# Zero fill of the last two Householder rows in pairs_dram, and new v_stored counts in the tridiagonal phase

A Trainium2 kernel in raw Bass, reviewed for correctness before it was run.

## The reference

~~~python
import numpy as np
import jax
import jax.numpy as jnp
def _softmax(x, axis=-1):
    return jax.nn.softmax(x, axis=axis)
def _gelu(x):
    return jax.nn.gelu(x, approximate=True)
def _silu(x):
    return jax.nn.silu(x)
def _sigmoid(x):
    return jax.nn.sigmoid(x)
def _layernorm(x, axis=-1, eps=1e-05):
    m = jnp.mean(x, axis=axis, keepdims=True)
    v = jnp.var(x, axis=axis, keepdims=True)
    return (x - m) / jnp.sqrt(v + eps)
def _scatter_add(tgt, idx, src, axis=0):
    return tgt.at[idx].add(src)
def _segment_sum(src, seg, n):
    return jax.ops.segment_sum(src, seg, n)
kernel_name = 'mk_adj_resnorm_d4_adj_r2_af9d91'
def setup_inputs(seed: int=0):
    np.random.seed(seed)
    _w = jnp.asarray
    def _rec_inputs():
        import jax
        import jax.numpy as jnp
        _gk = jax.random.key(seed)
        x = 7.22e-05 + 1 * jax.random.normal(jax.random.fold_in(_gk, 1), (64, 128, 128), jnp.float32)
        _a = jax.random.bernoulli(jax.random.fold_in(_gk, 2), 0.0625, (64, 128, 128))
        _a = jnp.logical_or(_a, jnp.swapaxes(_a, -1, -2))
        _a = jnp.logical_or(_a, jnp.eye(128, dtype=bool))
        _af = _a.astype(jnp.float32)
        _af = _af * jax.random.uniform(jax.random.fold_in(_gk, 3), (64, 128, 128), jnp.float32, 0.05, 1)
        adj = _af
        return (x, adj)
    x, adj = _rec_inputs()
    def _L0_gnn_setup():
        import jax, jax.numpy as jnp
        import numpy as np
        B, K, H = (32, 512, 128)
        LN_EPS = 1e-05
        def layer_norm(x, gamma, beta):
            mu = jnp.mean(x, axis=-1, keepdims=True)
            var = jnp.mean(jnp.square(x - mu), axis=-1, keepdims=True)
            return (x - mu) * jax.lax.rsqrt(var + LN_EPS) * gamma + beta
        key = jax.random.key(seed)
        k1, k2, k3, k4 = jax.random.split(key, 4)
        x = jax.random.normal(k1, (B, K, H), dtype=jnp.float32)
        adj = jax.random.uniform(k2, (B, K, K), dtype=jnp.float32)
        s = 1.0 / np.sqrt(H)
        W_rel = jax.random.normal(k3, (H, H), dtype=jnp.float32) * s
        b_rel = jnp.zeros((H,), dtype=jnp.float32)
        W_root = jax.random.normal(k4, (H, H), dtype=jnp.float32) * s
        ln_gamma = jnp.ones((H,), dtype=jnp.float32)
        ln_beta = jnp.zeros((H,), dtype=jnp.float32)
        return {'x': x, 'adj': adj, 'W_rel': W_rel, 'b_rel': b_rel, 'W_root': W_root, 'ln_gamma': ln_gamma, 'ln_beta': ln_beta}
    _L0_gnn_all = _L0_gnn_setup()
    _L0_gnn_in = {k: v for k, v in _L0_gnn_all.items() if k in ('W_rel', 'b_rel', 'W_root', 'ln_gamma', 'ln_beta')}
    del _L0_gnn_all
    def _L1_gnn_setup():
        import jax, jax.numpy as jnp
        import numpy as np
        from jax import lax
        DIM = 128
        EPS = 1e-05
        def _bn(h, g, b, m, v):
            scale = g / jnp.sqrt(v + EPS)
            return h * scale[None, :, None] + (b - m * scale)[None, :, None]
        def _conv1d(h, w, pad):
            return lax.conv_general_dilated(h, w, window_strides=(1,), padding=[(pad, pad)], dimension_numbers=('NCH', 'OIH', 'NCH'))
        key = jax.random.key(seed)
        ks = jax.random.split(key, 16)
        bs, n, d = (16, 1024, DIM)
        s = 0.05
        return {'x': jax.random.normal(ks[0], (bs, n, d), jnp.float32), 'mask': jnp.ones((bs, n, n), jnp.float32), 'w_se': jax.random.normal(ks[1], (3, d), jnp.float32) * s, 'b_se': jnp.zeros((3,), jnp.float32), 'conv1_w': jax.random.normal(ks[2], (d, d, 1), jnp.float32) * s, 'bn1_g': jnp.ones((d,), jnp.float32), 'bn1_b': jnp.zeros((d,), jnp.float32), 'bn1_m': jnp.zeros((d,), jnp.float32), 'bn1_v': jnp.ones((d,), jnp.float32), 'conv2_w': jax.random.normal(ks[3], (d, d, 17), jnp.float32) * s, 'bn2_g': jnp.ones((d,), jnp.float32), 'bn2_b': jnp.zeros((d,), jnp.float32), 'bn2_m': jnp.zeros((d,), jnp.float32), 'bn2_v': jnp.ones((d,), jnp.float32), 'w_msg': jax.random.normal(ks[4], (d, d), jnp.float32) * s, 'b_msg': jnp.zeros((d,), jnp.float32), 'w_ih': jax.random.normal(ks[5], (3 * d, 2 * d), jnp.float32) * s, 'b_ih': jnp.zeros((3 * d,), jnp.float32), 'w_hh': jax.random.normal(ks[6], (3 * d, d), jnp.float32) * s, 'b_hh': jnp.zeros((3 * d,), jnp.float32)}
    _L1_gnn_all = _L1_gnn_setup()
    _L1_gnn_in = {k: v for k, v in _L1_gnn_all.items() if k in ('w_se', 'b_se', 'conv1_w', 'bn1_g', 'bn1_b', 'bn1_m', 'bn1_v', 'conv2_w', 'bn2_g', 'bn2_b', 'bn2_m', 'bn2_v', 'w_msg', 'b_msg', 'w_ih', 'b_ih', 'w_hh', 'b_hh')}
    del _L1_gnn_all
    def _L2_gnn_setup():
        import jax, jax.numpy as jnp
        import numpy as np
        B, N, IN_DIM, HIDDEN, OUT_DIM = (32, 512, 128, 256, 128)
        key = jax.random.key(seed)
        k1, k2, k3, k4 = jax.random.split(key, 4)
        features = jax.random.normal(k1, (B, N, IN_DIM), dtype=jnp.float32)
        A = jax.random.uniform(k2, (B, N, N), dtype=jnp.float32)
        A = 0.5 * (A + jnp.swapaxes(A, -1, -2))
        lim0 = np.sqrt(6.0 / (IN_DIM + HIDDEN))
        lim1 = np.sqrt(6.0 / (HIDDEN + OUT_DIM))
        W0 = jax.random.uniform(k3, (HIDDEN, IN_DIM), minval=-lim0, maxval=lim0, dtype=jnp.float32)
        b0 = jnp.zeros((HIDDEN,), dtype=jnp.float32)
        W1 = jax.random.uniform(k4, (OUT_DIM, HIDDEN), minval=-lim1, maxval=lim1, dtype=jnp.float32)
        b1 = jnp.zeros((OUT_DIM,), dtype=jnp.float32)
        return {'features': features, 'A': A, 'W0': W0, 'b0': b0, 'W1': W1, 'b1': b1}
    _L2_gnn_all = _L2_gnn_setup()
    _L2_gnn_in = {k: v for k, v in _L2_gnn_all.items() if k in ('W0', 'b0', 'W1', 'b1')}
    del _L2_gnn_all
    def _L3_gnn_setup():
        import jax, jax.numpy as jnp
        import numpy as np
        D_IN = 128
        D_HID = 256
        key = jax.random.key(seed)
        k1, k2, k3, k4, k5, k6 = jax.random.split(key, 6)
        x = jax.random.normal(k1, (8, 2048, D_IN), dtype=jnp.float32)
        adj = jax.random.uniform(k2, (8, 2048, 2048), dtype=jnp.float32)
        s1 = 1.0 / np.sqrt(D_IN)
        s2 = 1.0 / np.sqrt(D_HID)
        W1 = jax.random.uniform(k3, (D_IN, D_HID), dtype=jnp.float32, minval=-s1, maxval=s1)
        b1 = jax.random.uniform(k4, (D_HID,), dtype=jnp.float32, minval=-s1, maxval=s1)
        W2 = jax.random.uniform(k5, (D_HID, D_IN), dtype=jnp.float32, minval=-s2, maxval=s2)
        b2 = jax.random.uniform(k6, (D_IN,), dtype=jnp.float32, minval=-s2, maxval=s2)
        eps = jnp.zeros((1,), dtype=jnp.float32)
        return {'x': x, 'adj': adj, 'eps': eps, 'W1': W1, 'b1': b1, 'W2': W2, 'b2': b2}
    _L3_gnn_all = _L3_gnn_setup()
    _L3_gnn_in = {k: v for k, v in _L3_gnn_all.items() if k in ('eps', 'W1', 'b1', 'W2', 'b2')}
    del _L3_gnn_all
    return {'x': x, 'adj': adj, 'L0_gnn_W_rel': _L0_gnn_in['W_rel'], 'L0_gnn_b_rel': _L0_gnn_in['b_rel'], 'L0_gnn_W_root': _L0_gnn_in['W_root'], 'L0_gnn_ln_gamma': _L0_gnn_in['ln_gamma'], 'L0_gnn_ln_beta': _L0_gnn_in['ln_beta'], 'L1_gnn_w_se': _L1_gnn_in['w_se'], 'L1_gnn_b_se': _L1_gnn_in['b_se'], 'L1_gnn_conv1_w': _L1_gnn_in['conv1_w'], 'L1_gnn_bn1_g': _L1_gnn_in['bn1_g'], 'L1_gnn_bn1_b': _L1_gnn_in['bn1_b'], 'L1_gnn_bn1_m': _L1_gnn_in['bn1_m'], 'L1_gnn_bn1_v': _L1_gnn_in['bn1_v'], 'L1_gnn_conv2_w': _L1_gnn_in['conv2_w'], 'L1_gnn_bn2_g': _L1_gnn_in['bn2_g'], 'L1_gnn_bn2_b': _L1_gnn_in['bn2_b'], 'L1_gnn_bn2_m': _L1_gnn_in['bn2_m'], 'L1_gnn_bn2_v': _L1_gnn_in['bn2_v'], 'L1_gnn_w_msg': _L1_gnn_in['w_msg'], 'L1_gnn_b_msg': _L1_gnn_in['b_msg'], 'L1_gnn_w_ih': _L1_gnn_in['w_ih'], 'L1_gnn_b_ih': _L1_gnn_in['b_ih'], 'L1_gnn_w_hh': _L1_gnn_in['w_hh'], 'L1_gnn_b_hh': _L1_gnn_in['b_hh'], 'L2_gnn_W0': _L2_gnn_in['W0'], 'L2_gnn_b0': _L2_gnn_in['b0'], 'L2_gnn_W1': _L2_gnn_in['W1'], 'L2_gnn_b1': _L2_gnn_in['b1'], 'L3_gnn_eps': _L3_gnn_in['eps'], 'L3_gnn_W1': _L3_gnn_in['W1'], 'L3_gnn_b1': _L3_gnn_in['b1'], 'L3_gnn_W2': _L3_gnn_in['W2'], 'L3_gnn_b2': _L3_gnn_in['b2']}
def reference(x, adj, L0_gnn_W_rel, L0_gnn_b_rel, L0_gnn_W_root, L0_gnn_ln_gamma, L0_gnn_ln_beta, L1_gnn_w_se, L1_gnn_b_se, L1_gnn_conv1_w, L1_gnn_bn1_g, L1_gnn_bn1_b, L1_gnn_bn1_m, L1_gnn_bn1_v, L1_gnn_conv2_w, L1_gnn_bn2_g, L1_gnn_bn2_b, L1_gnn_bn2_m, L1_gnn_bn2_v, L1_gnn_w_msg, L1_gnn_b_msg, L1_gnn_w_ih, L1_gnn_b_ih, L1_gnn_w_hh, L1_gnn_b_hh, L2_gnn_W0, L2_gnn_b0, L2_gnn_W1, L2_gnn_b1, L3_gnn_eps, L3_gnn_W1, L3_gnn_b1, L3_gnn_W2, L3_gnn_b2):
    import jax
    import jax.numpy as jnp
    def _L0_gnn_ref(x, adj, W_rel, b_rel, W_root, ln_gamma, ln_beta):
        import jax, jax.numpy as jnp
        import numpy as np
        B, K, H = (32, 512, 128)
        LN_EPS = 1e-05
        def layer_norm(x, gamma, beta):
            mu = jnp.mean(x, axis=-1, keepdims=True)
            var = jnp.mean(jnp.square(x - mu), axis=-1, keepdims=True)
            return (x - mu) * jax.lax.rsqrt(var + LN_EPS) * gamma + beta
        h = layer_norm(x, ln_gamma, ln_beta)
        agg = jnp.einsum('bij,bjh->bih', adj, h)
        conv = jnp.einsum('bkh,ho->bko', agg, W_rel) + b_rel + jnp.einsum('bkh,ho->bko', h, W_root)
        return x + jax.nn.relu(conv)
    def _L1_gnn_ref(x, mask, w_se, b_se, conv1_w, bn1_g, bn1_b, bn1_m, bn1_v, conv2_w, bn2_g, bn2_b, bn2_m, bn2_v, w_msg, b_msg, w_ih, b_ih, w_hh, b_hh):
        import jax, jax.numpy as jnp
        import numpy as np
        from jax import lax
        DIM = 128
        EPS = 1e-05
        def _bn(h, g, b, m, v):
            scale = g / jnp.sqrt(v + EPS)
            return h * scale[None, :, None] + (b - m * scale)[None, :, None]
        def _conv1d(h, w, pad):
            return lax.conv_general_dilated(h, w, window_strides=(1,), padding=[(pad, pad)], dimension_numbers=('NCH', 'OIH', 'NCH'))
        d = x.shape[-1]
        xc = jnp.transpose(x, (0, 2, 1))
        h = _bn(_conv1d(xc, conv1_w, 0), bn1_g, bn1_b, bn1_m, bn1_v)
        h = jax.nn.relu(h)
        h = _bn(_conv1d(h, conv2_w, 8), bn2_g, bn2_b, bn2_m, bn2_v)
        x_conv = jnp.transpose(jax.nn.relu(h + xc), (0, 2, 1))
        s = x @ w_se.T + b_se
        sq = jnp.sum(s * s, axis=-1)
        dist = sq[:, :, None] + sq[:, None, :] - 2.0 * jnp.einsum('bnd,bmd->bnm', s, s)
        A = jnp.exp(-dist) * mask
        msg = jax.nn.relu(x @ w_msg.T + b_msg)
        x_nmp = jnp.einsum('bnm,bmd->bnd', A, msg)
        x_in = jnp.concatenate([x_conv, x_nmp], axis=-1)
        gi = x_in @ w_ih.T + b_ih
        gh = x @ w_hh.T + b_hh
        gi_r, gi_z, gi_n = (gi[..., :d], gi[..., d:2 * d], gi[..., 2 * d:])
        gh_r, gh_z, gh_n = (gh[..., :d], gh[..., d:2 * d], gh[..., 2 * d:])
        r = jax.nn.sigmoid(gi_r + gh_r)
        z = jax.nn.sigmoid(gi_z + gh_z)
        nn_ = jnp.tanh(gi_n + r * gh_n)
        return (1.0 - z) * nn_ + z * x
    def _L2_gnn_ref(features, A, W0, b0, W1, b1):
        import jax, jax.numpy as jnp
        import numpy as np
        B, N, IN_DIM, HIDDEN, OUT_DIM = (32, 512, 128, 256, 128)
        deg = jnp.sum(A, axis=-1)
        d_isqrt = jax.lax.rsqrt(deg)
        n = A.shape[-1]
        Lap = deg[..., :, None] * jnp.eye(n, dtype=A.dtype) - A
        Lap_norm = d_isqrt[..., :, None] * Lap * d_isqrt[..., None, :]
        _, U = jnp.linalg.eigh(Lap_norm)
        agg = jnp.einsum('bmn,bmd->bnd', U, features)
        h = jax.nn.relu(jnp.einsum('bnd,hd->bnh', agg, W0) + b0)
        out = jnp.einsum('bnh,oh->bno', h, W1) + b1
        ret = jnp.einsum('bnm,bmo->bno', U, out)
        return ret
    def _L3_gnn_ref(x, adj, eps, W1, b1, W2, b2):
        import jax, jax.numpy as jnp
        import numpy as np
        D_IN = 128
        D_HID = 256
        aggregated = jnp.einsum('bnm,bmd->bnd', adj, x)
        h = (1.0 + eps) * x + aggregated
        h = jax.nn.relu(h @ W1 + b1)
        return h @ W2 + b2
    x = _layernorm(x + _L0_gnn_ref(x, adj, L0_gnn_W_rel, L0_gnn_b_rel, L0_gnn_W_root, L0_gnn_ln_gamma, L0_gnn_ln_beta), axis=-1)
    x = _layernorm(x + _L1_gnn_ref(x, adj, L1_gnn_w_se, L1_gnn_b_se, L1_gnn_conv1_w, L1_gnn_bn1_g, L1_gnn_bn1_b, L1_gnn_bn1_m, L1_gnn_bn1_v, L1_gnn_conv2_w, L1_gnn_bn2_g, L1_gnn_bn2_b, L1_gnn_bn2_m, L1_gnn_bn2_v, L1_gnn_w_msg, L1_gnn_b_msg, L1_gnn_w_ih, L1_gnn_b_ih, L1_gnn_w_hh, L1_gnn_b_hh), axis=-1)
    x = _layernorm(x + _L2_gnn_ref(x, adj, L2_gnn_W0, L2_gnn_b0, L2_gnn_W1, L2_gnn_b1), axis=-1)
    x = _layernorm(x + _L3_gnn_ref(x, adj, L3_gnn_eps, L3_gnn_W1, L3_gnn_b1, L3_gnn_W2, L3_gnn_b2), axis=-1)
    return x
_drawn_inputs = setup_inputs
def setup_inputs(seed=0):
    import zlib
    import numpy as np
    out = dict(_drawn_inputs(seed))
    spreads = {'L0_gnn_b_rel': (0.0, 0.1),
     'L0_gnn_ln_gamma': (1.0, 0.2),
     'L0_gnn_ln_beta': (0.0, 0.1),
     'L1_gnn_b_se': (0.0, 0.8),
     'L1_gnn_bn1_g': (1.0, 0.575),
     'L1_gnn_bn1_b': (0.0, 0.371),
     'L1_gnn_bn1_m': (0.0, 0.337),
     'L1_gnn_bn1_v': (1.0, 0.6),
     'L1_gnn_bn2_g': (1.0, 0.2),
     'L1_gnn_bn2_b': (0.0, 0.583),
     'L1_gnn_bn2_m': (0.0, 0.45),
     'L1_gnn_bn2_v': (1.0, 0.6),
     'L1_gnn_b_msg': (0.0, 0.1),
     'L1_gnn_b_ih': (0.0, 0.1),
     'L1_gnn_b_hh': (0.0, 0.306),
     'L2_gnn_b0': (0.0, 0.1),
     'L2_gnn_b1': (0.0, 0.1)}
    factors = {'L3_gnn_b1': 3.695}
    for name, (base, spread) in spreads.items():
        noise = np.random.default_rng([zlib.crc32(name.encode()), seed]).standard_normal(out[name].shape)
        drawn = base * np.exp(spread * noise) if base else spread * noise
        out[name] = jnp.asarray(drawn.astype(out[name].dtype))
    for name, factor in factors.items():
        out[name] = (out[name] * factor).astype(out[name].dtype)
    return out
~~~

## The kernel before

This version produced NaN or inf:

~~~text
NonfiniteError: pairs_dram has 1024 nan elements, 1.5625%
~~~

Parts that the change does not touch are left out, as marked.

~~~python
from contextlib import ExitStack
import numpy as np
import concourse.bass as bass
from concourse import mybir
F32 = mybir.dt.float32
U32 = mybir.dt.uint32
ALU = mybir.AluOpType
ACT = mybir.ActivationFunctionType
X = mybir.AxisListType.X
B, N, D = 64, 128, 128
LEAF = 16
NL = N // LEAF
LQ = NL // 2
LEVELS = (32, 64, 128)
PANELS = ((0, 2), (2, 4)) + tuple((b0, 8) for b0 in range(6, N - 2, 8))
TILES = 4
SWEEPS = 40
ROOT_ITERS = 8
GB = 16
EPS = 2.0 ** -24
ROWS = ("w_keep", "w_new", "e_keep", "e_new", "pole", "weight", "z")
PLANES = (["ident", "iota", "above", "own", f"cut{LEVELS[0]}"] + [f"block{s}" for s in LEVELS]
# ... lines 23 to 34 left out
def leaf_consts():
    i = np.arange(LEAF)
    eye = np.eye(LEAF, dtype=np.float32)
    row = np.concatenate([i, i - 100, eye.ravel(), eye[::-1].ravel()]).astype(np.float32)
    return np.broadcast_to(row, (128, row.size)).copy()
class Steps:
    def __init__(self, eng, sem):
# ... lines 42 to 56 left out
def graph_net(nc, args, outs):
    ctx = ExitStack()
    with ctx:
        def sb(name, shape, dt=F32):
            return ctx.enter_context(nc.sbuf_tensor(name, shape, dt))
        def sem(name):
            return ctx.enter_context(nc.semaphore(name))
        def scratch(name, shape):
            return nc.dram_tensor(name, shape, F32, kind="Internal").ap()
        pairs_dram = scratch("pairs_dram", (N, 2, B, N))
        lap_dram = scratch("lap_dram", (B, N, N))
        tri_dram = scratch("tri_dram", (2, B, N))
# ... lines 69 to 77 left out
        psum = ctx.enter_context(nc.psum_tensor("psum", [128, 8, 512], F32))
# ... lines 79 to 88 left out
        HALF = N // 2
        PAIRS = 2 * 8
        AW = N + PAIRS
        SLOTS = B if TILES == 1 else 128
        SPAN, OWNED, MW = 128 // TILES, B // TILES, SLOTS // TILES
# ... lines 94 to 104 left out
        PER = 16 // TILES
        carve(AW)
        v_masked = carve(TILES, PER * (MW + 8))
        w_rows = sb("w_rows", [128, 4, N])
        scan_part = sb("dot_parts", [128, PAIRS, 4])
        VR = 8
        v_rows = big_b[:, 0:VR * N].rearrange("p (k n) -> p k n", n=N)
        tri_h = sb("tri", [128, 3, N])
        tau_h = tri_h[:, 2, :]
# ... lines 114 to 140 left out
        left, right = vt[:, 0:16, :], vt[:, 16:32, :]
        cols = sb("cols", [N, 8, B])
        g_d = sb("g_d", [B, N])
        g_z = sb("g_z", [B, N])
        g_ds = sb("g_ds", [B, N])
        g_zs = sb("g_zs", [B, N])
        g_on = sb("g_on", [B, N])
        g_rank = sb("g_rank", [B, N])
        g_rows = sb("g_rows", [B, len(ROWS), N])
        g_dall = sb("g_dall", [B, N])
        g_onout = sb("g_onout", [B, N])
        sc_t = sb("sc_t", [128, 7, NL // 2])
        rank_c = sb("rank_c", [N, GB])
        consts_in = sem("consts_in")
        adj_g_in = sem("adj_g_in")
        vstep = sem("vector_step")
        vloop = sem("vector_loop_step")
        root_wanted = sem("root_wanted")
        root_ready = sem("root_ready")
        tri_ready = sem("tri_ready")
        tri_stored = sem("tri_stored")
        lanes_in = sem("lanes_in")
        leaves_ready = sem("leaves_ready")
        leaves_stored = sem("leaves_stored")
        vt_cleared = sem("vt_cleared")
        leaves_in = sem("leaves_in")
        all_sem = {}
        def S(name):
            if name not in all_sem:
                all_sem[name] = sem(name)
            return all_sem[name]
        block = ctx.enter_context(nc.Block())
        A = args
        g1 = lambda i: gs[:, i:i + 1]
        def v_laplacian(v, st):
            v.wait_ge(adj_g_in, 16)
            v.wait_ge(consts_in, 32)
            st(v.tensor_reduce(deg[:, :], adj_g, X, ALU.add))
            v.tensor_copy(disq[:, :], deg[:, :]).then_inc(root_wanted, 1)
            v.wait_ge(root_ready, 1)
            st(v.reciprocal(disq[:, :], disq[:, :]))
            diag = big_b[0:B, ::N + 1]
            st(v.tensor_tensor(diag, diag, deg[:, :], ALU.subtract))
            st(v.tensor_tensor(adj_g, adj_g, over(disq[:, :], N, 2), ALU.mult))
            st(v.tensor_tensor(adj_g, adj_g, over(disq[:, :], N, 1), ALU.mult))
            st(v.tensor_tensor(lap_g, adj_g, adj_g.rearrange("g i j -> g j i"), ALU.add))
            st(v.tensor_scalar(adj_g, lap_g, -0.5, None, ALU.mult))
            v.sem_inc(S("lap_ready"), 1)
        def v_tridiagonal(v, st, lp):
            st(v.memset(tri_h[:, :, :], 0.0))
            st(v.memset(w_rows[:, :, :], 0.0))
            st(v.memset(gs_h[:, 0:1], 1e-30))
            v.sem_inc(S("tri_started"), 1)
            h1 = lambda i: gs_h[0:SLOTS, i:i + 1]
            s2x, s2, rt, nz, nnz, nz1, t1, t0, be, db, b1, tau, pv, a2, half_tau2, neg_tau, bs = (h1(i) for i in range(1, 18))
            vec = lambda i: gvec_h[0:SLOTS, i, :]
            col, stale, base, red, scaled, coef, junk = (vec(i) for i in range(7))
            own = pl["own"][0:SLOTS, 0:4]
            V = v_rows[0:SLOTS]
            P, T = past[0:SLOTS], terms[0:SLOTS]
            d_, e_, tau_ = (tri_h[0:SLOTS, i, :] for i in range(3))
            v.wait_ge(S("lap_stored"), 16)
            st(v.memset(v_rows[:, :, :], 0.0))
            st(v.memset(v_rows[:, 0, 1:2], 1.0))
            def reflect(k, j):
                x = slice(k + 2, N)
                al = col[:, k + 1:k + 2]
                n_x = lp.go(v.tensor_tensor_reduce(junk[:, x], col[:, x], col[:, x], 1.0, 0.0, ALU.mult, ALU.add, s2x))
                lp.go(v.tensor_copy(d_[:, k:k + 1], col[:, k:k + 1]))
                if j > 0:
                    lp.go(v.tensor_copy(P[:, k + 1:, 2 * j - 1], w_rows[0:SLOTS, (k - 1) % 4, k + 1:]))
                lp.after(n_x)
                v.scalar_tensor_tensor(s2, al, al, s2x, ALU.mult, ALU.add).then_inc(root_wanted, 1)
                lp.go(v.tensor_scalar(nz, s2x, 0.0, None, ALU.is_gt))
                n_t = lp.go(v.tensor_scalar(t1, al, 0.0, -1.0, ALU.is_ge, ALU.mult))
                n_z = lp.go(v.tensor_scalar(nnz, s2x, 0.0, -1.0, ALU.is_gt, ALU.mult))
                lp.after(n_t)
                lp.go(v.tensor_scalar(t1, t1, 0.5, None, ALU.add))
                lp.after(n_z)
                lp(v.tensor_scalar(nz1, nnz, 1.0, None, ALU.add))
                v.wait_ge(root_ready, k + 2)
                lp(v.reciprocal(t0, rt))
                lp(v.scalar_tensor_tensor(t0, s2, t0, rt, ALU.mult, ALU.add))
                lp(v.scalar_tensor_tensor(t0, t0, t1, al, ALU.mult, ALU.subtract))
                n_b = lp.go(v.scalar_tensor_tensor(b1, t0, nnz, nz1, ALU.mult, ALU.add))
                n_e = lp.go(v.scalar_tensor_tensor(be, t0, nz, al, ALU.mult, ALU.add))
                lp.go(v.tensor_tensor(db, t0, nz, ALU.mult))
                lp.after(n_b)
                n_b = lp.go(v.reciprocal(b1, b1))
                lp.after(n_e)
                n_e = lp.go(v.scalar_tensor_tensor(bs, be, 0.0, be, ALU.is_equal, ALU.add))
                lp.after(n_b)
                v.tensor_scalar(V[:, k % VR, x], col[:, x], b1, None, ALU.mult).then_inc(S("v_row"), 1)
                lp.after(n_e)
                n_e = lp.go(v.reciprocal(bs, bs))
                lp.go(v.tensor_copy(e_[:, k:k + 1], be))
                lp.after(n_e)
                lp(v.tensor_tensor(tau, bs, db, ALU.mult))
                n_h = lp.go(v.scalar_tensor_tensor(half_tau2, tau, 0.5, tau, ALU.mult, ALU.mult))
                lp.go(v.tensor_scalar(neg_tau, tau, -1.0, None, ALU.mult))
                lp.go(v.tensor_copy(tau_[:, k:k + 1], tau))
            def advance(k, u, size):
                j, w = u, N - k - 1
                live = slice(k + 1, N)
                vk = V[:, k % VR, live]
                many = 2 * j
                if u < size - 1:
                    stale_col = psum[0:SLOTS, 2 + (u + 1) // 4, (u + 1) % 4 * N + k + 1:(u + 1) % 4 * N + N]
                    if j:
                        lp.go(v.tensor_copy(coef[:, 0:many:2], P[:, k + 1, 1:many:2]))
                        lp(v.tensor_copy(coef[:, 1:many:2], P[:, k + 1, 0:many:2]))
                        lp(v.tensor_tensor(T[:, live, 0:many], P[:, live, 0:many], over(coef[:, 0:many], w, 1), ALU.mult))
                        lp(v.tensor_reduce(base[:, live], T[:, live, 0:many], X, ALU.add))
                    v.wait_ge(S("columns_ps"), TILES * (k_panel + 1))
                    if j:
                        lp(v.tensor_tensor(base[:, live], base[:, live], stale_col, ALU.add))
                    else:
                        lp(v.tensor_copy(base[:, live], stale_col))
                if k >= VR - 1:
                    v.wait_ge(S("v_stored"), 16 * (k - VR + 2))
                if k < N - 3:
                    lp.go(v.memset(V[:, (k + 1) % VR, max(k + 2 - VR, 0):k + 2], 0.0))
                    lp.go(v.memset(V[:, (k + 1) % VR, k + 2:k + 3], 1.0))
                v.wait_ge(S("v_row"), k + 1)
                lp(v.tensor_copy(P[:, live, 2 * j], vk))
                v.wait_ge(S("matvec_ps"), (k + 1) * TILES)
                y = psum[0:SLOTS, 0, 0:4 * (w + many)].rearrange("p (r n) -> p r n", r=4)
                if j:
                    dots = y[:, :, w:].rearrange("p r d -> p d r")
                    n_d = lp.go(v.tensor_tensor(part[:, 0:many, :], dots, over(own, many, 1), ALU.mult))
                n_y = lp.go(v.tensor_tensor(T[:, live, 0:4], y[:, :, 0:w].rearrange("p r n -> p n r"), over(own, w, 1), ALU.mult))
                if j:
                    lp.after(n_d)
                    lp(v.tensor_reduce(coef[:, 0:many], part[:, 0:many, :], X, ALU.add))
                    lp.go(v.tensor_tensor(T[:, live, 4:4 + many], P[:, live, 0:many], over(coef[:, 0:many], w, 1), ALU.mult))
                lp.after(lp.n)
                lp(v.tensor_reduce(red[:, live], T[:, live, 0:4 + many], X, ALU.add))
                n_p = lp.go(v.tensor_tensor_reduce(junk[:, live], red[:, live], vk, 1.0, 0.0, ALU.mult, ALU.add, pv))
                lp.go(v.tensor_scalar(scaled[:, live], red[:, live], neg_tau, None, ALU.mult))
                lp.after(n_p)
                lp(v.tensor_tensor(a2, pv, half_tau2, ALU.mult))
                if k >= 4:
                    v.wait_ge(S("w_stored"), (k - 3) * 16)
                wn = w_rows[0:SLOTS, k % 4, live]
                v.scalar_tensor_tensor(wn, vk, a2, scaled[:, live], ALU.mult, ALU.add).then_inc(S("w_row"), 1)
                v.wait_ge(S("w_row"), k + 1)
                if u < size - 1:
                    lp(v.tensor_tensor(base[:, live], base[:, live], wn, ALU.add))
                    lp(v.scalar_tensor_tensor(col[:, live], vk, wn[:, 0:1], base[:, live], ALU.mult, ALU.add))
            part = scan_part[0:SLOTS]
            for k_panel, (b0, size) in enumerate(PANELS):
                v.wait_ge(S("first_ps"), TILES * (k_panel + 1))
                lp(v.tensor_copy(col[:, b0:], psum[0:SLOTS, 1, b0:N]))
                for u in range(size):
                    reflect(b0 + u, u)
                    advance(b0 + u, u, size)
                    lp.rewind()
                b1_ = b0 + size
                for c in range(4):
                    for s in range(4):
                        v.wait_ge(S(f"update_ps{s}"), 4 * k_panel + c + 1)
                        trailing = anode[:, 16 * c:16 * c + 16, b1_:N].rearrange("p (q s) n -> p q s n", s=4)[:, :, s, :]
                        upd = psum[:, 4 + s, 0:4 * (N - b1_)].rearrange("p (q n) -> p q n", q=4)
                        v.tensor_tensor(trailing, trailing, upd, ALU.add).then_inc(S("update_read"), 1)
            v.wait_ge(S("update_read"), 16 * len(PANELS))
            v.wait_ge(S("first_ps"), TILES * (len(PANELS) + 1))
            st(v.tensor_copy(d_[:, N - 2:N - 1], psum[0:SLOTS, 1, N - 2:N - 1]))
            st(v.tensor_copy(e_[:, N - 2:N - 1], psum[0:SLOTS, 1, N - 1:N]))
            v.wait_ge(S("columns_ps"), TILES * (len(PANELS) + 1))
            st(v.tensor_copy(d_[:, N - 1:N], psum[0:SLOTS, 2, 2 * N - 1:2 * N]))
            if TILES > 1:
                v.sem_inc(S("tri_slots"), 1)
                v.wait_ge(S("tri_in"), 16)
            big2 = gvec[:, 0:2, :]
            st(v.scalar_tensor_tensor(big2, tri[:, :, :], -1.0, tri[:, :, :], ALU.mult, ALU.max))
            st(v.tensor_reduce(g1(20), big2.rearrange("g a n -> g (a n)"), X, ALU.max))
            st(v.tensor_scalar(g1(20), g1(20), 1e-30, None, ALU.max))
            st(v.reciprocal(g1(21), g1(20)))
            st(v.tensor_scalar(tri[:, :, :], tri[:, :, :], g1(21), None, ALU.mult))
            st(v.scalar_tensor_tensor(gvec[:, 0, :], tri[:, 1, :], -1.0, tri[:, 1, :], ALU.mult, ALU.max))
            cut = gvec[:, 0, LEAF - 1:N - 1:LEAF]
            for dd in (tri[:, 0, LEAF - 1:N - 1:LEAF], tri[:, 0, LEAF:N:LEAF]):
                st(v.tensor_tensor(dd, dd, cut, ALU.subtract))
            st(v.tensor_copy(gvec[:, 5, :], tri[:, 1, :]))
            v.sem_inc(tri_ready, 1)
        def v_leaves(v, st, lp):
# ... lines 327 to 336 left out
            flip, nflip = s(0), s(1)
            st(v.scalar_tensor_tensor(t16(0), l_tri[:, 0], -1.0, l_tri[:, 0], ALU.mult, ALU.max))
            st(v.tensor_tensor(flip, t16(0)[:, :, LEAF - 1], t16(0)[:, :, 0], ALU.is_lt))
            st(v.tensor_scalar(nflip, flip, -1.0, 1.0, ALU.mult, ALU.add))
# ... lines 341 to 368 left out
            GAM, Y, R, P, R_INV, P_INV = range(6)
# ... lines 370 to 382 left out
            with v.Fori(0, SWEEPS) as sw:
                lp.go(v.tensor_tensor(t16(0)[:, :, 0:LEAF - 1], d16[:, :, 0:LEAF - 1], d16[:, :, 1:LEAF], ALU.mult))
                lp(v.memset(t16(0)[:, :, LEAF - 1:LEAF], 0.0))
                lp(v.scalar_tensor_tensor(t16(0), t16(0), -1.0, t16(0), ALU.mult, ALU.max))
                lp(v.tensor_scalar(t16(0), t16(0), EPS * EPS, None, ALU.mult))
                lp(v.tensor_tensor(t16(1), e16, t16(0), ALU.is_le))
# ... lines 389 to 414 left out
                v.wait_ge(root_ready, sw * 4 + (N - 1 + 1))
                lp(v.tensor_scalar(t0, t1, 1e-30, None, ALU.max))
                lp(v.reciprocal(t0, t0))
                lp(v.tensor_tensor(t0, t0, at3[:, 1, :], ALU.mult))
# ... lines 419 to 425 left out
                lp(v.tensor_tensor(g, df, t2, ALU.mult))
                lp.go(v.tensor_scalar(rt_, rt_, 1e-30, None, ALU.max))
                lp(v.tensor_scalar(g, g, 0.5, 1e18, ALU.mult, ALU.min))
                lp(v.tensor_scalar(g, g, -1e18, None, ALU.max))
                lp(v.tensor_tensor(t1, g, g, ALU.mult))
                lp(v.tensor_scalar(t1, t1, 1.0, None, ALU.add))
# ... lines 432 to 459 left out
                for i in reversed(range(L1)):
                    j = i + 1
                    n_r = lp.go(v.scalar_tensor_tensor(pair(R, j), over(pstate, 2, 2), 1e-36, b_or_0[:, :, :, i], ALU.max, ALU.add))
                    n_d = lp.go(v.scalar_tensor_tensor(prod_d, pstate, 1e-36, dsig[:, :, i], ALU.max, ALU.mult))
                    lp.after(n_r)
                    lp.go(v.reciprocal(pair(R_INV, j), pair(R, j)))
# ... lines 466 to 515 left out
                lp.after(n_pick)
                lp.go(v.tensor_scalar(rc, rc, 1e-36, None, ALU.max))
                lp(v.tensor_tensor(t0, ra, ra, ALU.mult))
                lp(v.reciprocal(rc, rc))
# ... lines 520 to 541 left out
                v.wait_ge(root_ready, sw * 4 + (N - 1 + 4))
                lp.go(v.tensor_scalar(tmp, cs4, 1e-30, None, ALU.max))
                lp(v.reciprocal(t0, t2))
                lp.go(v.reciprocal(tmp, tmp))
# ... lines 546 to 595 left out
        WIDE = GB * N
        GS = tuple(WIDE // s for s in LEVELS)
        NSOLVE = tuple(B // g for g in GS)
        SOLVES = tuple(sum(NSOLVE[:i]) for i in range(len(LEVELS)))
        NBATCH = B // GB
# ... lines 601 to 611 left out
        def v_level_rows(v, st, lp, lev):
# ... lines 613 to 623 left out
            tmx = gs[:, 34:34 + nb]
            st(v.scalar_tensor_tensor(rho, e_cut, -1.0, e_cut, ALU.mult, ALU.max))
            st(v.tensor_scalar(rho, rho, 2.0, None, ALU.mult))
            st(v.tensor_scalar(sgn, e_cut, 0.0, 2.0, ALU.is_ge, ALU.mult))
# ... lines 628 to 632 left out
            for src, dst in ((db, tol), (zb, tmx)):
                raw = g_d[:, :] if dst is tol else g_z[:, :]
                st(v.scalar_tensor_tensor(gvec[:, 0, :], raw, -1.0, raw, ALU.mult, ALU.max))
                st(v.tensor_reduce(dst, t, X, ALU.max))
            st(v.tensor_tensor(tol, tol, tmx, ALU.max))
            st(v.tensor_scalar(tol, tol, 8 * EPS, None, ALU.mult))
            live, key = gvec[:, 1, :], gvec[:, 2, :]
            st(v.tensor_tensor(t, zb, over(rho, blk, 2), ALU.mult))
            st(v.scalar_tensor_tensor(gvec[:, 0, :], gvec[:, 0, :], -1.0, gvec[:, 0, :], ALU.mult, ALU.max))
            st(v.tensor_tensor(blocks(live), t, over(tol, blk, 2), ALU.is_gt))
            st(v.tensor_scalar(gvec[:, 0, :], live, -100.0, 100.0, ALU.mult, ALU.add))
# ... lines 644 to 695 left out
            R = {n: blocks(g_rows[:, i, :]) for i, n in enumerate(ROWS)}
# ... lines 697 to 783 left out
            st(v.tensor_copy(fl(9), fl(1)))
            st(v.tensor_scalar(sc_w[:, 9:11, :], sc_w[:, 9:11, :], 1e-30, None, ALU.max))
            st(v.tensor_copy(sc_w[:, 11:13, :], sc_w[:, 9:11, :]))
            v.sem_inc(root_wanted, 1)
# ... lines 788 to 825 left out
        NODE_COLS = (("rank", lambda: g_rank[:, :]), ("pole", lambda: g_rows[:, ROWS.index("pole"), :]),
                     ("weight", lambda: g_rows[:, ROWS.index("weight"), :]), ("on", lambda: g_onout[:, :]),
                     ("d", lambda: g_dall[:, :]))
        def v_level_merge(v, st, lp, lev):
# ... lines 830 to 846 left out
            with v.Fori(0, nsolve) as i:
# ... lines 848 to 873 left out
                lp(v.tensor_tensor(gap, gap, t1, ALU.add))
                lp(v.tensor_scalar(gap, gap, 1e-30, None, ALU.max))
                lp(v.tensor_scalar(offv, on, -16.0, 16.0, ALU.mult, ALU.add))
                def sums():
# ... lines 878 to 901 left out
                with v.Fori(0, ROOT_ITERS) as it:
# ... lines 903 to 920 left out
                    lp(v.scalar_tensor_tensor(t0, t1, -4.0, t0, ALU.mult, ALU.add))
                    lp(v.tensor_scalar(qx, t0, 1e-30, None, ALU.max))
                    v.tensor_copy(qq, qx).then_inc(root_wanted, 1)
                    lp(v.tensor_scalar(le, aa, 0.0, None, ALU.is_le))
# ... lines 925 to 939 left out
                    lp(v.tensor_tensor(num, num, den, ALU.mult))
                    lp(v.scalar_tensor_tensor(num, num, 1e-20, gap, ALU.max, ALU.min))
                    lp(v.tensor_tensor(eta, num, sgm, ALU.mult))
                    park()
# ... lines 944 to 948 left out
                lp(v.tensor_reduce(t0, mr, X, ALU.add))
                lp(v.tensor_scalar(qx, t0, 1e-30, None, ALU.max))
                v.tensor_copy(qq, qx).then_inc(root_wanted, 1)
                lp(v.tensor_tensor(dy, org, eta, ALU.add))
# ... lines 953 to 1005 left out
        FB = 4
# ... lines 1007 to 1040 left out
        NF = B // FB
# ... lines 1042 to 1053 left out
        PB = lambda b, n=N: psum[:, b, :].rearrange("p (g n) -> p g n", g=FB)
        def v_front(v, st, lp):
# ... lines 1056 to 1073 left out
            with v.Fori(0, NF) as i:
# ... lines 1075 to 1081 left out
                v.wait_ge(S("conv_ps"), i + 1)
                lp(v.scalar_tensor_tensor(flat(x1), psum[:, 3, :], 0.0, flat(xin), ALU.max, ALU.add))
                lp(v.tensor_tensor(x1, x1, xin, ALU.add))
                v_layernorm(v, lp, x1, x1, i * 3 + 4)
# ... lines 1086 to 1100 left out
                lp(v.tensor_tensor(xcT, xcT, x1T, ALU.add))
                v.tensor_scalar(xcT, xcT, 0.0, None, ALU.max).then_inc(S("xc_ready"), 1)
                v.wait_ge(S("e_ready"), i + 1)
                v.tensor_tensor(at4, e4, adjT, ALU.mult).then_inc(S("at_ready"), 1)
# ... lines 1105 to 1357 left out
        WEIGHT_DMAS = 24
# ... lines 1359 to 1374 left out
        def t_tridiagonal(t):
            whole = pl["ident"][0:SLOTS, 0:SLOTS]
            for k_panel, (b0, size) in enumerate(PANELS + ((N - 2, 2),)):
# ... lines 1378 to 1393 left out
                for u in range(size):
                    k = b0 + u
                    t.wait_ge(S("v_row"), k + 1)
                    t.transpose(psum[:, 1, 0:SLOTS], v_rows[0:SLOTS, k % VR, :], whole).then_inc(S("v_node_ps"), 1)
                    t.wait_ge(S("v_weights"), k + 1)
                    if k:
# ... lines 1400 to 1410 left out
                    t.wait_ge(S("v_column"), k + 1)
                    t.transpose(psum[:, 1, N:N + SLOTS], w_rows[0:SLOTS, k % 4, :], whole).then_inc(S("w_node_ps"), 1)
                b1 = b0 + size
                t.wait_ge(S("rows_in"), 64 * b1)
# ... lines 1415 to 1491 left out
        def _(t):
# ... lines 1493 to 1499 left out
            for lev, blk in enumerate(LEVELS):
# ... lines 1501 to 1510 left out
                with t.Fori(0, NSOLVE[lev]) as i:
                    one = lambda g: vt[:, bass.ds(g, 1), :].rearrange("p o n -> p (o n)")
                    for u in range(subs):
                        done = NBATCH * lev + u + 1
                        t.wait_ge(S("perm_ready"), i * subs + done)
                        for g in range(GB):
                            ins = t.matmul(bank(0, g), perm[:, g, :], one(i * GS[lev] + u * GB + g), start=True, stop=True)
                        ins.then_inc(S("w_ps"), 1)
                        t.wait_ge(S("w_copied"), i * subs + done)
                        for g in range(GB):
                            ins = t.matmul(bank(4, g), deflate[:, g, :], w_full[:, g, :], start=True, stop=True)
                        ins.then_inc(S("y_ps"), 1)
                        t.wait_ge(S("y_ps"), i * subs + done)
                        if u < subs - 1:
                            t.sem_inc(S("perm_free"), 1)
                        t.wait_ge(S("y_copied"), i * subs + done)
                    for u in range(subs):
                        done = NBATCH * lev + u + 1
                        t.wait_ge(S("sec_ready"), i * subs + done)
                        for g in range(GB):
                            ins = t.transpose(bank(0, g), sec[:, g, :], ident)
                        ins.then_inc(S("sec_ps"), 1)
                        t.wait_ge(S("secT_copied"), i * subs + done)
                        if u < subs - 1:
                            t.sem_inc(S("sec_free"), 1)
                        for g in range(GB):
                            ins = t.matmul(bank(4, g), w_full[:, g, :], one(i * GS[lev] + u * GB + g), start=True, stop=True)
                        ins.then_inc(S("vn_ps"), 1)
                        t.wait_ge(S("vt_new"), i * subs + done)
                    t.sem_inc(S("perm_free"), 1)
                    t.sem_inc(S("sec_free"), 1)
            t_tail(t)
        @block.gpsimd
        def _(p):
            p.wait_ge(S("front_done"), 1)
            p.wait_ge(S("lap_ready"), 1)
            p.memset(v_masked[:, :, :], 0.0).then_inc(S("masks_zero"), 1)
            p.wait_ge(tri_ready, 1)
            p.memset(vt[:, :, :], 0.0).then_inc(vt_cleared, 1)
            pool_lp = Steps(p, S("pool_loop_step"))
            p_rotate(p, pool_lp)
            p.sem_inc(S("deflate_spread"), 1)
            for lev in range(len(LEVELS)):
                p_level(p, pool_lp, lev)
        @block.sync
        def _(sy):
            sy.dma_start(plane[:, :, :], A["planes"]).then_inc(consts_in, 16)
            sy.dma_start(leafc[:, :], A["leaf_consts"]).then_inc(consts_in, 16)
            loads = [(w_rel, A["L0_gnn_W_rel"]), (w_root, A["L0_gnn_W_root"]), (w_conv1, A["conv1T"]),
                     (w_se, A["w_seT"]), (w_msg, A["w_msgT"]),
                     (w_ih.rearrange("p (h n) -> p h n", h=2), A["w_ihT"].rearrange("(h p) n -> p h n", h=2)),
                     (w_hh, A["w_hhT"]), (w0T, A["W0T"]),
                     (w1T.rearrange("p (h n) -> p h n", h=2), A["W1T"].rearrange("(h p) n -> p h n", h=2)),
                     (w3a, A["L3_gnn_W1"]),
                     (w3b.rearrange("p (h n) -> p h n", h=2), A["L3_gnn_W2"].rearrange("(h p) n -> p h n", h=2)),
                     (conv2, A["conv2T"]), (par[:, 0:12], A["columns"]),
                     (par[:, 12:13], A["L3_gnn_eps"].rearrange("(a b) -> a b", a=1).broadcast_to([D, 1])),
                     (lngb[:, 0, :], A["L0_gnn_ln_gamma"].rearrange("(a b) -> a b", a=1).broadcast_to([N, D])),
                     (lngb[:, 1, :], A["L0_gnn_ln_beta"].rearrange("(a b) -> a b", a=1).broadcast_to([N, D]))]
            r1 = lambda n: A[n].rearrange("(a b) -> a b", a=1)
            loads += [(b_rel, r1("L0_gnn_b_rel")), (b_se, A["b_se4"]), (b_msg, r1("L1_gnn_b_msg")),
                      (b_g[:, 0:384], r1("L1_gnn_b_ih")), (b_hh, r1("L1_gnn_b_hh")),
                      (b_o2, r1("L2_gnn_b1")), (b_o3, r1("L3_gnn_b2")), (b_g[:, 384:512], r1("L0_gnn_b_rel"))]
            assert len(loads) == WEIGHT_DMAS
            for dst, src in loads:
                sy.dma_start(dst, src).then_inc(S("weights_in"), 16)
            xd, ad = A["x"].rearrange("g n c -> n g c"), A["adj"].rearrange("g n c -> n g c")
            x2d = x2_dram.rearrange("g n c -> n g c")
            sy.wait_ge(S("front_ready"), 1)
            sy.dma_start(adjb, ad[:, 0:FB, :]).then_inc(S("x_in"), 16)
            sy.dma_start(xin, xd[:, 0:FB, :]).then_inc(S("x_in"), 16)
            with sy.Fori(0, NF - 1) as i:
                sy.wait_ge(S("adjT_ps"), i + 1)
                sy.dma_start(adjb, ad[:, bass.ds(i * FB + FB, FB), :]).then_inc(S("x_in"), 16)
                sy.wait_ge(S("x1_ready"), i + 1)
                sy.dma_start(xin, xd[:, bass.ds(i * FB + FB, FB), :]).then_inc(S("x_in"), 16)
                sy.wait_ge(S("x2_ready"), i + 2)
                sy.dma_start(x2d[:, bass.ds(i * FB, FB), :], x2o).then_inc(S("x2_stored"), 16)
            sy.wait_ge(S("x2_ready"), NF + 1)
            sy.dma_start(x2d[:, B - FB:, :], x2o).then_inc(S("x2_stored"), 16)
            sy.wait_ge(S("x2_stored"), NF * 16 + 16)
            sy.wait_ge(S("front_done"), 1)
            sy.dma_start(big_b[0:B, :], A["adj"].rearrange("g i j -> g (i j)")).then_inc(adj_g_in, 16)
            sy.wait_ge(S("lap_ready"), 1)
            sy.dma_start(lap_dram, adj_g).then_inc(S("lap_stored"), 16)
            sy.wait_ge(S("lap_stored"), 16)
            sy.dma_start(anode[:, :, 0:N], lap_dram.rearrange("g i j -> i g j")).then_inc(S("anode_in"), 16)
            for k_panel, (b0, size) in enumerate(PANELS):
                for u in range(size):
                    k = b0 + u
                    by_s = pairs_dram[k].rearrange("c (q s) n -> c s q n", s=4)
                    if u == 0 and k_panel:
                        for s in range(4):
                            sy.wait_ge(S(f"update_ps{s}"), 4 * k_panel)
                    for c, row, stored in ((0, v_rows[0::2, k % VR, :], "v"), (1, w_rows[0::2, k % 4, :], "w")):
                        sy.wait_ge(S(f"{stored}_row"), k + 1)
                        sy.dma_start(pairs_dram[k, c], row).then_inc(S(f"{stored}_stored"), 16)
                        sy.wait_ge(S(f"{stored}_stored"), 16 * (k + 1))
                        for side, r in ((left, 2 * u + c), (right, 2 * u + 1 - c)):
                            sy.dma_start(side[r::32, :, :], by_s[c]).then_inc(S("rows_in"), 16)
            if TILES > 1:
                sy.wait_ge(S("tri_slots"), 1)
                sy.dma_start(tri_g[:, :, :], tri_h[0::2]).then_inc(S("tri_in"), 16)
            sy.wait_ge(tri_ready, 1)
            sy.dma_start(tri_dram.rearrange("a g n -> g a n"), tri[:, :, :]).then_inc(tri_stored, 16)
            sy.wait_ge(tri_stored, 16)
            lanes = tri_dram.rearrange("a g (h w) -> a (g h) w", h=2)
            for a in range(2):
                sy.dma_start(l_tri[:, a].rearrange("p q i -> p (q i)"), lanes[a]).then_inc(lanes_in, 16)
            sy.wait_ge(leaves_ready, 1)
            sy.dma_start(leaf_d_dram.rearrange("g (h w) -> (g h) w", h=2), l_arr[:, 0].rearrange("p q i -> p (q i)"))\
                .then_inc(leaves_stored, 16)
            sy.dma_start(leaf_v_dram.rearrange("g (h q) c r -> (g h) (q c r)", h=2),
                         l_z.rearrange("p q c r -> p (q c r)")).then_inc(leaves_stored, 16)
            sy.wait_ge(leaves_stored, 32)
            sy.wait_ge(vt_cleared, 1)
            for b in range(NL):
                rr = slice(b * LEAF, (b + 1) * LEAF)
                sy.dma_start(vt[rr, :, rr], leaf_v_dram[:, b].rearrange("g c r -> c g r")).then_inc(leaves_in, 16)
            sy.dma_start(col["dn"], leaf_d_dram.rearrange("g n -> n g"), allow_slow_non_contiguous=True).then_inc(leaves_in, 16)
            for lev in range(len(LEVELS)):
                sy.wait_ge(S("rows_ready"), lev + 1)
                nb, blk = N // LEVELS[lev], LEVELS[lev]
                stored = rows_dram.rearrange("(b r g n) -> g r b n", b=nb, r=len(ROWS), g=B)
                for b in range(nb):
                    sy.dma_start(stored[:, :, b, :], g_rows[:, :, b * blk:(b + 1) * blk]).then_inc(S("rows_stored"), 16)
                sy.wait_ge(S("rows_stored"), 16 * sum(N // x for x in LEVELS[:lev + 1]))
                sy.wait_ge(S("merged"), lev + 1)
                with sy.Fori(0, NSOLVE[lev]) as i:
                    for kinds, free, came in ((slice(0, 4), "deflate_spread", "scan_rows_in"),
                                              (slice(4, len(ROWS)), "solved", "pole_rows_in")):
                        sy.wait_ge(S(free), i + (SOLVES[lev] + 1))
                        of_block = rows_dram.rearrange("(b r g n) -> b r g n", b=nb, r=len(ROWS), g=B)
                        for b in range(nb):
                            rr = slice(b * blk, (b + 1) * blk)
                            src = of_block[b][kinds, bass.ds(i * GS[lev], GS[lev]), :]
                            sy.dma_start(row_tiles[rr, kinds, :].rearrange("p r (g n) -> p r g n", n=blk),
                                         src.unsqueeze(0).broadcast_to([blk, src.shape[0], GS[lev], blk])).then_inc(S(came), 16)
            sy.wait_ge(S("eig_done"), 1)
            vd = pairs_dram[:, 0]
            od = outs["out"].rearrange("g n c -> n g c")
            sy.dma_start(adjb, ad[:, 0:FB, :]).then_inc(S("tail_in"), 16)
            sy.dma_start(vhT, vd[:, 0:FB, :]).then_inc(S("tail_in"), 16)
            sy.dma_start(xin, x2d[:, 0:FB, :]).then_inc(S("tail_in"), 16)
            with sy.Fori(0, NF - 1) as i:
                sy.wait_ge(S("vh_ps"), i + 1)
                sy.dma_start(adjb, ad[:, bass.ds(i * FB + FB, FB), :]).then_inc(S("tail_in"), 16)
                sy.wait_ge(S("vc_ps"), i + 1)
                sy.dma_start(vhT, vd[:, bass.ds(i * FB + FB, FB), :]).then_inc(S("tail_in"), 16)
                sy.wait_ge(S("x3_ready"), i + 1)
                sy.dma_start(xin, x2d[:, bass.ds(i * FB + FB, FB), :]).then_inc(S("tail_in"), 16)
                sy.wait_ge(S("out_ready"), i + 2)
                sy.dma_start(od[:, bass.ds(i * FB, FB), :], out4).then_inc(S("out_stored"), 16)
            sy.wait_ge(S("out_ready"), NF + 1)
            sy.dma_start(od[:, B - FB:, :], out4).then_inc(S("out_stored"), 16)
            sy.wait_ge(S("out_stored"), NF * 16 + 16)
def layouts(i):
    c = np.ascontiguousarray
    a = {n: c(i[n]) for n in ("x", "adj", "L0_gnn_W_rel", "L0_gnn_W_root", "L0_gnn_b_rel", "L0_gnn_ln_gamma",
                              "L0_gnn_ln_beta", "L1_gnn_b_msg", "L1_gnn_b_ih", "L1_gnn_b_hh", "L2_gnn_b1",
                              "L3_gnn_eps", "L3_gnn_W1", "L3_gnn_W2", "L3_gnn_b2")}
    a["conv1T"] = c(np.asarray(i["L1_gnn_conv1_w"])[:, :, 0].T)
# ... lines 1673 to 1686 left out
def kernel(**inputs):
# ... lines 1688 to 1691 left out
    args = {n: nc.dram_tensor(n, a.shape, mybir.dt.from_np(a.dtype), kind="ExternalInput").ap() for n, a in arrays.items()}
    out = nc.dram_tensor("out", (B, N, D), F32, kind="ExternalOutput").ap()
# ... lines 1694 to 1696 left out
~~~

## The change

The tail loads `pairs_dram[:, 0]` for all 128 values of k, but the panels only produce reflectors 0 to 125, so rows 126 and 127 were never written. The change stores two zero rows there, taken from ring slots 6 and 7 of `v_rows` just after the ring is cleared and before any reflector uses them. A new semaphore `rows_zero` tells the sync engine that the ring is clear. Because the extra DMA counts on `v_stored`, every later wait on that semaphore moves up by 16, and the vector engine waits for the zero store before it refills ring slots.

~~~diff
--- before.py
+++ after.py
@@ -201,8 +201,9 @@
             d_, e_, tau_ = (tri_h[0:SLOTS, i, :] for i in range(3))
             v.wait_ge(S("lap_stored"), 16)
             st(v.memset(v_rows[:, :, :], 0.0))
             st(v.memset(v_rows[:, 0, 1:2], 1.0))
+            v.sem_inc(S("rows_zero"), 1)
             def reflect(k, j):
                 x = slice(k + 2, N)
                 al = col[:, k + 1:k + 2]
                 n_x = lp.go(v.tensor_tensor_reduce(junk[:, x], col[:, x], col[:, x], 1.0, 0.0, ALU.mult, ALU.add, s2x))
@@ -255,10 +256,9 @@
                     if j:
                         lp(v.tensor_tensor(base[:, live], base[:, live], stale_col, ALU.add))
                     else:
                         lp(v.tensor_copy(base[:, live], stale_col))
-                if k >= VR - 1:
-                    v.wait_ge(S("v_stored"), 16 * (k - VR + 2))
+                v.wait_ge(S("v_stored"), 16 + 16 * max(k - VR + 2, 0))
                 if k < N - 3:
                     lp.go(v.memset(V[:, (k + 1) % VR, max(k + 2 - VR, 0):k + 2], 0.0))
                     lp.go(v.memset(V[:, (k + 1) % VR, k + 2:k + 3], 1.0))
                 v.wait_ge(S("v_row"), k + 1)
@@ -1594,19 +1594,21 @@
             sy.wait_ge(S("lap_ready"), 1)
             sy.dma_start(lap_dram, adj_g).then_inc(S("lap_stored"), 16)
             sy.wait_ge(S("lap_stored"), 16)
             sy.dma_start(anode[:, :, 0:N], lap_dram.rearrange("g i j -> i g j")).then_inc(S("anode_in"), 16)
+            sy.wait_ge(S("rows_zero"), 1)
+            sy.dma_start(pairs_dram[N - 2:, 0].rearrange("k g n -> g k n"), v_rows[0::2, VR - 2:, :]).then_inc(S("v_stored"), 16)
             for k_panel, (b0, size) in enumerate(PANELS):
                 for u in range(size):
                     k = b0 + u
                     by_s = pairs_dram[k].rearrange("c (q s) n -> c s q n", s=4)
                     if u == 0 and k_panel:
                         for s in range(4):
                             sy.wait_ge(S(f"update_ps{s}"), 4 * k_panel)
-                    for c, row, stored in ((0, v_rows[0::2, k % VR, :], "v"), (1, w_rows[0::2, k % 4, :], "w")):
+                    for c, row, stored, done in ((0, v_rows[0::2, k % VR, :], "v", k + 2), (1, w_rows[0::2, k % 4, :], "w", k + 1)):
                         sy.wait_ge(S(f"{stored}_row"), k + 1)
                         sy.dma_start(pairs_dram[k, c], row).then_inc(S(f"{stored}_stored"), 16)
-                        sy.wait_ge(S(f"{stored}_stored"), 16 * (k + 1))
+                        sy.wait_ge(S(f"{stored}_stored"), 16 * done)
                         for side, r in ((left, 2 * u + c), (right, 2 * u + 1 - c)):
                             sy.dma_start(side[r::32, :, :], by_s[c]).then_inc(S("rows_in"), 16)
             if TILES > 1:
                 sy.wait_ge(S("tri_slots"), 1)
~~~

## The check

The check is the build for the chip, then a run in the instruction-level simulator with its race detector on. The run must end, and the outputs must be finite and agree with the reference within bounds. The ways it can end:

A. it passes
B. a data race: two accesses to the same memory (SBUF, PSUM or DRAM) that nothing orders, a PSUM bank conflict among them
C. a semaphore race: a wait that different increments can meet, or an increment or clear that is not ordered with a wait and can change what the wait sees
D. deadlock or hang: instructions wait on each other for ever, whether the build finds the cycle, the simulator stops, or the run times out
E. NaN or inf turns up in an output or on the way
F. wrong values: finite, but they differ from the reference by more than the check allows
G. a read of memory that was never written or still holds another tile's data, or an access out of bounds
H. the build refuses the kernel: no space, an operand or instruction that the hardware rules do not allow, or a check of the builder such as low-precision accumulation
I. the chip stops the program with an error

## The review, before the run

**Cause of the old NaN.** `PANELS` covers k = 0..125. The first tail load, `vd[:, 0:FB, :]`, has 128·4·128 = 65536 elements. Two missing rows are 2·4·128 = 1024 of them, or 1.5625%, exactly the reported figure. The new DMA writes `pairs_dram[N - 2:, 0]`, which is those two rows for all 64 graphs. That hole is closed.

**Shapes.** The destination after `"k g n -> g k n"` is [64, 2, 128]. The source `v_rows[0::2, VR - 2:, :]` is 64 partitions by 2 slots by 128. Both are fp32, and the partition step of 2 is the one already used by the row stores. Safe.

**Content of slots 6 and 7.** `st(v.memset(v_rows[:, :, :], 0.0))` clears them, and the following memset touches slot 0 only. `sem_inc(rows_zero)` follows `st`, the same idiom as `tri_started`. Safe.

**Overwrite of slots 6 and 7.** The first write to slot 6 is the memset in `advance(5)`. Vector passed `w_stored >= 16` in `advance(4)`. Sync issues w row 0 only after `v_stored >= 32` at k = 0, so the zero store has finished by then. There is no data race on the ring, even without the new vector wait.

**DRAM order.** Sync waits for 32 at k = 0, which needs both the zero store and row 0. The tail read comes later on the same engine. Safe.

**Steady-state counts.** `advance(7)` waits for 16 + 16 = 32, meaning zero store plus row 0, and refills slot 0. In general 16 + 16(k − 6) covers the zero store and rows 0..k−7. Sync's `16 * done` with `done = k + 2` matches, and w keeps k + 1. From row 1 on, each v store is issued after the full count of its predecessors.

**Deadlock.** Vector raises `rows_zero` after `lap_stored`. Sync issues the anode load before it waits for `rows_zero`. No cycle.

**`v_stored` at k = 0, the least trustworthy place.** Sync issues the zero store with `.then_inc(S("v_stored"), 16)` and does not wait for it. Its next wait is `sy.wait_ge(S("v_row"), k + 1)`, after which row 0 is issued with another 16 on the same semaphore. Only then does it wait for 32.

`v_row` becomes 1 in `reflect(0)`, before vector reaches its own wait in `advance(0)`. That wait is `16 + 16 * max(0 - 8 + 2, 0)` = 16. Two DMAs of 16 may therefore be in flight against a wait for 16. The zero store, row 0, or a mixture of their partial increments can meet it.

The DMA page of the Trainium skill says that one queue does not complete its DMAs in order, and that in-flight transfers need separate semaphores. The same value of 16 is awaited for k = 1..6.

The old code had no such ambiguity. Each v store was issued only after the previous full count, so every multiple of 16 named one set of rows. The visible groups that share a semaphore, such as `consts_in`, `lanes_in`, `leaves_stored` and `rows_in`, are awaited at their totals.

The ambiguity does no harm to data, because of the `w_stored` chain above. In time the zero store would normally finish long before row 0 is issued. A detector that works from ordering rather than timing still sees a wait that different increments can satisfy. A `sy.wait_ge(S("v_stored"), 16)` after the zero store, or a semaphore of its own, would remove it.

**Past this point.** The tail arithmetic has not run with finite data in this version. The tau entries for rows 126 and 127 come from the zero memset of `tri_h`, so zero reflectors there are consistent. Eigenvector signs matter because of the relu between the two uses of U, so a value error remains possible.

Chances: A 0.21, B 0.04, C 0.58, D 0.02, E 0.04, F 0.08, G 0.01, H 0.01, I 0.01.

Forecast: C

## The result

The version failed with a semaphore race.

~~~text
SemaphoreRace: DVE (I-294) waits for semaphore $144 v_stored >= 16, which can be met by SP (I-23874) (incremented it to 16) and also by SP (I-23876) (incremented it to 32): on hardware the wait may pass after either.
~~~

## The repair

A later version passed the same check. Against the failing version:

~~~diff
--- before.py
+++ after.py
@@ -251,19 +251,22 @@
                         lp.go(v.tensor_copy(coef[:, 0:many:2], P[:, k + 1, 1:many:2]))
                         lp(v.tensor_copy(coef[:, 1:many:2], P[:, k + 1, 0:many:2]))
                         lp(v.tensor_tensor(T[:, live, 0:many], P[:, live, 0:many], over(coef[:, 0:many], w, 1), ALU.mult))
                         lp(v.tensor_reduce(base[:, live], T[:, live, 0:many], X, ALU.add))
                     v.wait_ge(S("columns_ps"), TILES * (k_panel + 1))
                     if j:
                         lp(v.tensor_tensor(base[:, live], base[:, live], stale_col, ALU.add))
                     else:
                         lp(v.tensor_copy(base[:, live], stale_col))
-                v.wait_ge(S("v_stored"), 16 + 16 * max(k - VR + 2, 0))
+                if k >= VR - 1:
+                    v.wait_ge(S("v_stored"), 16 * (k - VR + 2))
+                if k == VR - 3:
+                    v.wait_ge(S("ends_stored"), 16)
                 if k < N - 3:
                     lp.go(v.memset(V[:, (k + 1) % VR, max(k + 2 - VR, 0):k + 2], 0.0))
                     lp.go(v.memset(V[:, (k + 1) % VR, k + 2:k + 3], 1.0))
                 v.wait_ge(S("v_row"), k + 1)
                 lp(v.tensor_copy(P[:, live, 2 * j], vk))
                 v.wait_ge(S("matvec_ps"), (k + 1) * TILES)
                 y = psum[0:SLOTS, 0, 0:4 * (w + many)].rearrange("p (r n) -> p r n", r=4)
                 if j:
                     dots = y[:, :, w:].rearrange("p r d -> p d r")
@@ -1590,30 +1593,30 @@
             sy.dma_start(x2d[:, B - FB:, :], x2o).then_inc(S("x2_stored"), 16)
             sy.wait_ge(S("x2_stored"), NF * 16 + 16)
             sy.wait_ge(S("front_done"), 1)
             sy.dma_start(big_b[0:B, :], A["adj"].rearrange("g i j -> g (i j)")).then_inc(adj_g_in, 16)
             sy.wait_ge(S("lap_ready"), 1)
             sy.dma_start(lap_dram, adj_g).then_inc(S("lap_stored"), 16)
             sy.wait_ge(S("lap_stored"), 16)
             sy.dma_start(anode[:, :, 0:N], lap_dram.rearrange("g i j -> i g j")).then_inc(S("anode_in"), 16)
             sy.wait_ge(S("rows_zero"), 1)
-            sy.dma_start(pairs_dram[N - 2:, 0].rearrange("k g n -> g k n"), v_rows[0::2, VR - 2:, :]).then_inc(S("v_stored"), 16)
+            sy.dma_start(pairs_dram[N - 2:, 0].rearrange("k g n -> g k n"), v_rows[0::2, VR - 2:, :]).then_inc(S("ends_stored"), 16)
             for k_panel, (b0, size) in enumerate(PANELS):
                 for u in range(size):
                     k = b0 + u
                     by_s = pairs_dram[k].rearrange("c (q s) n -> c s q n", s=4)
                     if u == 0 and k_panel:
                         for s in range(4):
                             sy.wait_ge(S(f"update_ps{s}"), 4 * k_panel)
-                    for c, row, stored, done in ((0, v_rows[0::2, k % VR, :], "v", k + 2), (1, w_rows[0::2, k % 4, :], "w", k + 1)):
+                    for c, row, stored in ((0, v_rows[0::2, k % VR, :], "v"), (1, w_rows[0::2, k % 4, :], "w")):
                         sy.wait_ge(S(f"{stored}_row"), k + 1)
                         sy.dma_start(pairs_dram[k, c], row).then_inc(S(f"{stored}_stored"), 16)
-                        sy.wait_ge(S(f"{stored}_stored"), 16 * done)
+                        sy.wait_ge(S(f"{stored}_stored"), 16 * (k + 1))
                         for side, r in ((left, 2 * u + c), (right, 2 * u + 1 - c)):
                             sy.dma_start(side[r::32, :, :], by_s[c]).then_inc(S("rows_in"), 16)
             if TILES > 1:
                 sy.wait_ge(S("tri_slots"), 1)
                 sy.dma_start(tri_g[:, :, :], tri_h[0::2]).then_inc(S("tri_in"), 16)
             sy.wait_ge(tri_ready, 1)
             sy.dma_start(tri_dram.rearrange("a g n -> g a n"), tri[:, :, :]).then_inc(tri_stored, 16)
             sy.wait_ge(tri_stored, 16)
             lanes = tri_dram.rearrange("a g (h w) -> a (g h) w", h=2)
~~~

## Which parts matter

Each of these was run through the same check:

- only the part of the repair at lines 260 to 260 (from `v.wait_ge(S("v_stored"), 16 + 16 * max(k - VR + 2, 0))`) of the failing version: deadlocked ("DeadlockException: Deadlock detected! / simulate(): machine quiescent with 21 timeline(s) still parked — deadlock: /   core 0 I-16079: parked on SemWait { wait: SyncWait { sync_type: semaphore, id: 211, ant_name: Some("w_node_ps"), wait_mode: sem_ge_imm, wait_value: Some(6), wait_reg: None }, receive_overhead_ns: 8 }")
- only the part of the repair at lines 1599 to 1599 (from `sy.dma_start(pairs_dram[N - 2:, 0].rearrange("k g n -> g k n"), v_rows`) of the failing version: deadlocked ("DeadlockException: Deadlock detected! / simulate(): machine quiescent with 65 timeline(s) still parked — deadlock: /   core 0 I-16059: parked on SemWait { wait: SyncWait { sync_type: semaphore, id: 104, ant_name: Some("root_wanted"), wait_mode: sem_ge_imm, wait_value: Some(4), wait_reg: None }, receive_overhead_ns: 8 }")
- only the part of the repair at lines 1607 to 1610 (from `for c, row, stored, done in ((0, v_rows[0::2, k % VR, :], "v", k + 2),`) of the failing version: failed with a semaphore race ("SemaphoreRace: SP (I-23878) waits for semaphore $144 v_stored >= 16, which can be met by SP (I-23874) (incremented it to 16) and also by SP (I-23876) (incremented it to 32): on hardware the wait may pass after either.")
- the repair without its part at lines 260 to 260 (from `v.wait_ge(S("v_stored"), 16 + 16 * max(k - VR + 2, 0))`) of the failing version: passed the check
- the repair without its part at lines 1599 to 1599 (from `sy.dma_start(pairs_dram[N - 2:, 0].rearrange("k g n -> g k n"), v_rows`) of the failing version: failed with a semaphore race ("SemaphoreRace: SP (I-23872) waits for semaphore $153 v_stored >= 16, which can be met by SP (I-23868) (incremented it to 16) and also by SP (I-23870) (incremented it to 32): on hardware the wait may pass after either.")
- the repair without its part at lines 1607 to 1610 (from `for c, row, stored, done in ((0, v_rows[0::2, k % VR, :], "v", k + 2),`) of the failing version: deadlocked ("DeadlockException: Deadlock detected! / simulate(): machine quiescent with 65 timeline(s) still parked — deadlock: /   core 0 I-16053: parked on SemWait { wait: SyncWait { sync_type: semaphore, id: 104, ant_name: Some("root_wanted"), wait_mode: sem_ge_imm, wait_value: Some(4), wait_reg: None }, receive_overhead_ns: 8 }")

## Why

**The fault.** The change puts a second DMA on `v_stored` and lets it overlap the first row store. The sync engine issues the zero store with `.then_inc(S("v_stored"), 16)` and does not wait for it. Its next wait, at k = 0, is `sy.wait_ge(S(f"{stored}_row"), k + 1)` on `v_row`. It then issues row 0, also with an increment of 16 on `v_stored`, and only afterwards waits for `16 * done` = 32.

Vector raises `v_row` in `reflect(0)`. In `advance(0)` it reaches `v.wait_ge(S("v_stored"), 16 + 16 * max(k - VR + 2, 0))`. With VR = 8 this is 16 for k = 0..6. Both stores can be in flight at that moment, and nothing orders row 0's increment after this wait. By code order on the sync engine, the increment to 16 is the zero store's and the increment to 32 is row 0's. These are the two sources that the message names.

From k = 7 the count is unambiguous. The wait is 32, and row 1 is issued only after the sync engine has seen 32.

**The repair.** Two parts are needed together. Line 1599 moves the zero store to `ends_stored`. Lines 1607 to 1610 bring the sync engine's wait back to `16 * (k + 1)`. Now only row stores count on `v_stored`, and each is issued after the full count of the one before, so every multiple of 16 means one set of rows. This cures the ambiguity.

The partial runs confirm the pair:

- Line 1599 alone, and the repair without lines 1607 to 1610, both deadlock. The sync engine waits for 32 at k = 0 while only row 0's 16 can arrive, and the `left` and `right` loads come after that wait in its code. Tensor's `t.wait_ge(S("rows_in"), 64 * b1)` needs 128 after the first panel. The parked `root_wanted` wait for 4 fits this: the Laplacian raises it to 1 and `reflect(k)` to k + 2, so 4 belongs to `reflect(2)`, the start of the second panel.
- Lines 1607 to 1610 alone, and the repair without line 1599, race again. The wait that the message names is then the sync engine's own wait for 16, because the zero store still counts on `v_stored`.
- Line 260 alone deadlocks. Vector waits for `ends_stored` in `advance(5)`, and nothing printed raises it. The parked `w_node_ps` wait for 6 is consistent with that trip.
- The repair without line 260 passes.

So the rewritten vector waits, the one on `ends_stored` included, are not what removes the race. With row stores alone on `v_stored`, the failing version's vector wait asks only for rows 0..k−6 at k = 7 and later, and for row 0 before that. Both are available by then.

**Not settled.** In the passing variant without line 260, no printed line waits on `ends_stored`. Nothing shown explains why the detector accepts the later write to slots 6 and 7, or the tail's read of rows 126 and 127, without such a wait. The wait in `advance(5)` states that order explicitly, but the runs do not show it to be required.

A `sy.wait_ge(S("v_stored"), 16)` directly after the zero store, with the failing version's other counts kept, should also remove the message (not run).

## On a chip

In this version probably only the checker objects, and this rests on the code: vector first overwrites slot 6 in `advance(5)`, after `advance(4)` has waited for w row 0, which the sync engine stores only after `v_stored` has reached 32. The pattern itself is dangerous, since the Trainium skill's page "DMA: Bandwidth & Descriptors" reports stale data read on trn2 when two DMAs in flight shared one semaphore.

## The review in hindsight

The forecast was right, and so was the mechanism. The deciding step was to evaluate `16 + 16 * max(0 - 8 + 2, 0)` at k = 0, and to notice that the sync engine waits for `v_row`, not for `v_stored`, between its two increments. Asking separately whether the data was safe kept the review from calling it a data race.

One flaw is in the suggested cure. The review says that "a semaphore of its own, would remove it" without adding that the sync engine's `done = k + 2` must then go back to k + 1. The run with only line 1599 changed shows that moving the increment alone deadlocks. The line `sy.wait_ge(S(f"{stored}_stored"), 16 * done)` would have shown this: it asks for 32 at k = 0 when only row 0's 16 is left on the semaphore.

## What to carry to other kernels

When a one-off DMA is added to a semaphore that already counts a stream, check that the issuer waits for its full count before the next DMA on that semaphore is issued. Otherwise a wait for the lower count can have two possible sources, even when the data is protected by another chain. Giving the extra DMA its own semaphore takes it out of the stream's count, but check what then waits for it before its source is overwritten or its result read, and recompute each wait that had been raised for it: here the issuer's own wait, left at the raised count, ended in a deadlock, while the vector engine's raised wait could still be met. Work out the first trips with numbers, because a clamp such as `max(k - VR + 2, 0)` makes early trips wait on a count that later trips never use.
